# A change to a kernel

A Trainium2 kernel in raw Bass. Each change is traced through the code before it is run; then its result is given, and at the end why.

## The inputs

From the reference program:

~~~python
kernel_name = 'mk_prb_d2_jaxref_r8_c8ced8'
~~~

The reference program's inputs, by name, type and shape:

~~~text
L0_attn_x: float32 [2, 512, 256]
L0_attn_Wq: float32 [256, 128]
L0_attn_Wk: float32 [256, 128]
L0_attn_Wkg1: float32 [256, 16]
L0_attn_Wkg2: float32 [16, 128]
L0_attn_bkg2: float32 [128]
L0_attn_Wv: float32 [256, 256]
L0_attn_Wg: float32 [256, 256]
L0_attn_bg: float32 [256]
L0_attn_Wo: float32 [256, 256]
L0_attn_ln1_w: float32 [256]
L0_attn_ln2_w: float32 [256]
L0_attn_W1: float32 [256, 704]
L0_attn_W3: float32 [256, 704]
L0_attn_W2: float32 [704, 256]
L0_ffn_w_gate_up: float32 [2048, 256]
L0_ffn_w_proj: float32 [256, 1024]
L1_attn_w_qkv: float32 [256, 768]
L1_attn_b_qkv: float32 [768]
L1_attn_w_out: float32 [256, 256]
L1_attn_b_out: float32 [256]
L1_ffn_Wq: float32 [256, 256]
L1_ffn_Wk: float32 [256, 256]
L1_ffn_Wv: float32 [256, 256]
L1_ffn_Wo: float32 [256, 256]
L1_ffn_w_ln1: float32 [256]
L1_ffn_w_ln2: float32 [256]
L1_ffn_Wr: float32 [8, 256]
L1_ffn_Wg: float32 [8, 512, 256]
L1_ffn_Wu: float32 [8, 512, 256]
L1_ffn_Wd: float32 [8, 256, 512]
~~~

## The kernel

This version passes the check below. Parts that the changes do not touch are left out, as marked.

~~~python
import math
import numpy as np
import concourse.bass as bass
from concourse import mybir
from concourse.alu_op_type import AluOpType as ALU
F32 = mybir.dt.float32
F32R = mybir.dt.float32r
BF16 = mybir.dt.bfloat16
I32 = mybir.dt.int32
U32 = mybir.dt.uint32
ACT = mybir.ActivationFunctionType
AX = mybir.AxisListType
P = 128
# ... lines 14 to 16 left out
NC = 2
TPC = CH // P
NT = NC * TPC
H = 16
# ... lines 21 to 58 left out
class Tally:
    def __init__(self, sem, order):
        self.sem, self.order, self.n = sem, order, 0
    def tick(self, key):
        self.n += 1
        known = self.order.setdefault(key, self.n)
        assert known == self.n, (key, known, self.n)
        return self.sem, 1
    def upto(self, key):
        return self.sem, self.order.get(key, 1)
def build(nc, orders, w_pack, t_pack, c_pack, r_pack, e_pack, vec_pack, bias_pack, blank_pack, x_in, out):
    from contextlib import ExitStack
    ctx = ExitStack()
    with ctx:
# ... lines 73 to 95 left out
        identb = sb("identb", [P], BF16)
# ... lines 97 to 137 left out
        m1, _ = plan([("w1h", [2, SWH], F32R), ("w1l", [2, SWH], F32R), ("w3h", [2, SWH], F32R),
                      ("w3l", [2, SWH], F32R)], ffw_at)
        qka_at = o
        m2, o = plan([("QT", [NC * CH], F32), ("KT", [NC * CH], F32), ("AT", [NC * CH], F32)], o)
        m3, _ = plan([("w2h", [6, D], F32R), ("w2l", [6, D], F32R)], qka_at)
# ... lines 143 to 151 left out
        m7, _ = plan([("fixed", [CH], F32), ("fh", [2, CH], F32R), ("fl", [2, CH], F32R)], o)
# ... lines 153 to 160 left out
        qkv_w, _ = plan([("qkv0h", [2 * 768], F32R), ("qkv0l", [2 * 768], F32R), ("qkv1h", [2 * 768], F32R),
                         ("qkv1l", [2 * 768], F32R)], slot_at[1])
# ... lines 163 to 170 left out
        l1a, _ = plan([("P3", [2, 3, 4, CH], BF16)], o)
        l1c, o2 = plan([("qkt", [3, CH], F32), ("rr", [2, CH], F32), ("rt", [2, 4, 4, 8], F32), ("P3c", [4, CH], BF16)], mlp_at)
        p3x, _ = plan([("P3x", [2, 4, CH], BF16)], xa_at)
        wo_w, _ = plan([("wo0h", [512], F32R), ("wo0l", [512], F32R), ("wo1h", [512], F32R), ("wo1l", [512], F32R),
                        ("wrh", [256], F32R), ("wrl", [256], F32R)], x1_at)
# ... lines 176 to 182 left out
        moe, _ = plan([("wall", [NE * EW], F32)], region + 4608)
        m, _ = plan([("xga", [XGA, ROW], F32)], region + 103424)
# ... lines 185 to 193 left out
        m, _ = plan([("ys", [NYS, D], F32)], xa_at)
        moe.update(m)
        m, _ = plan([("A3h", [KC, CH], F32R), ("A3l", [KC, CH], F32R)], region + 4608)
# ... lines 197 to 226 left out
        banks = [ctx.enter_context(nc.psum_tensor(f"bank{i}", [P, CH], F32)) for i in range(8)]
# ... lines 228 to 231 left out
        s_stg = [sem(f"stage{i}_loaded") for i in range(NSTG)]
# ... lines 233 to 312 left out
        bhid = tally("block_hidden")
        bht = tally("block_hidden_turned")
        by = tally("block_result")
        units = [("ff", c) for c in range(NC)] + [("sw", c) for c in range(NC)]
        steps, first = [], {}
        for u in units:
            first[u] = len(steps)
            n = FF_STEPS if u[0] == "ff" else 6
            steps += [(u, m, n) for m in range(n)]
        def steps_of(u):
            return [s for s in range(len(steps)) if steps[s][0] == u]
        FF = [s for c in range(NC) for s in steps_of(("ff", c))]
        SWS = [s for c in range(NC) for s in steps_of(("sw", c))]
        LAG = 2
        PN = [0, 2, 1, 3]
        def branch(n):
            return 1 - n // 2, n % 2
        def tile(u):
            a, c = branch(PN[u // TPC])
            return a, c, c * TPC + u % TPC
        PIECES = [0, 4, 8, 10, 1, 5, 2, 6, 9, 11, 3, 7]
        N_GLA = NC * H
        def x_bank(c, v, k):
            if c == 0:
                return (2 if v == "x1" else 4) + k
            return 4 + k
        def p_bank(c, j):
            return ((0, 1, 2, 4, 5, 6, 7, 3), (4, 5, 5, 4, 5, 4, 5, 4))[c][j]
        VALUE = [0, 2, 4, 6, 1, 3, 5, 7]
        def readout(i):
            return L0["QS"][:, i % 8, :] if i % 8 < 2 else QSX[:, i % 8 - 2, :]
        ff_slot = {6 + int(1.5 * s): s for s in FF}
        later = {10: [("ot", 0, 0)], 18: [("ot", 0, 1)], 34: [("ot", 1, 1)]}
        TERN_BANKS = (3, 6, 7)
        pj = lambda c, *js: [("proj", c, j) for j in js]
        low_at = lambda c, *js: [("low", c, j) for j in js]
        tr = lambda c, v, *ks: [("tr", c, v, k) for k in ks]
        PROLOGUE = [("norm", 0, 0), ("norm", 0, 1)] + tr(0, "x1", 0, 1) + [("cast",), ("norm", 1, "stat")] + pj(0, 0)
        PROLOGUE += [("norm", 1, "guess"), ("norm", 1, "newton")] + pj(0, 1, 7) + [("z", 0)] + pj(0, 2) + [("e1", 0)] + pj(0, 3)
        PROLOGUE += [("sp", 0)] + low_at(0, 3) + pj(0, 4) + [("norm", 1, 1)] + pj(0, 5, 6)
        PROLOGUE += [("ternA", PIECES[0]), ("ternA", PIECES[1])]
        timed = []
        def put(slot, *items):
            timed.extend((slot, it) for it in items)
        for i in range(N_GLA):
            put(i, ("rep", i), ("upd", i), ("scan", i), ("read", i))
        RED_SLOT = [6, 10, 14, 18, 22, 26, 30, 33]
        for g in range(N_GLA // 4):
            put(RED_SLOT[g], ("red", g))
        for n, p in enumerate(PIECES):
            put(max(n - 1, 0), ("tern", p, 0))
            put(n, ("tern", p, 1))
            put(n + 1, ("tern", p, 2))
            if n >= 2:
                put(n - 2, ("ternA", p))
        put(0, *low_at(0, 4, 5, 6), *tr(1, "x1", 0))
        put(1, *tr(1, "x1", 1))
        put(2, *pj(1, 0))
        put(3, *pj(1, 1))
        put(4, *pj(1, 7, 2))
        put(5, ("z", 1))
        put(6, ("e1", 1))
        put(7, ("sp", 1))
        put(5, *pj(1, 3))
        for t in range(TPC):
            put(2 * t + 1, ("xn", t))
        put(6, *pj(1, 4), *low_at(1, 3))
        put(7, *pj(1, 5), *low_at(1, 4))
        put(8, *pj(1, 6), *low_at(1, 5))
        put(9, *low_at(1, 6), *tr(0, "xt", 0))
        put(10, *tr(0, "xt", 1), *tr(1, "xt", 0))
        put(11, *tr(1, "xt", 1))
        SILU_SLOT = [8, 9, 10, 11]
        for c in range(NC):
            for pr in range(2):
                put(SILU_SLOT[2 * c + pr], ("silug", c, pr))
        FF_SLOT = [12, 13, 14, 15, 16, 17, 18, 19, 21, 22, 23, 24, 25, 26, 27, 28]
        OUT_SLOT = [14, 15, 16, 17, 18, 19, 20, 21, 23, 24, 25, 26, 27, 28, 29, 30]
        for s in FF:
            put(FF_SLOT[s], ("in", s), ("hm", s), ("fl", s))
# ... lines 393 to 398 stand in the diff
        W2_SLOT = [34, 34, 34]
        for j in range(3):
            put(W2_SLOT[j], ("w", "w2", j))
        put(11, ("ot", 0, 0))
        put(19, ("ot", 0, 1))
        put(19, ("otok", 0, 0))
        put(20, ("otok", 0, 1))
        GN_SLOT = [21, 24, 25]
        for n in range(3):
            put(GN_SLOT[n], ("gn", 0, n + 1))
        for pr in range(2):
            put(21 + pr, ("gate", 0, pr))
        put(27, ("ot", 1, 0))
        put(26, ("got", 0, 0))
        put(27, ("got", 0, 1))
        put(28, ("wo", 0, 0))
        put(29, ("wo", 0, 1))
        put(32, ("rms", 0, 0), ("rms", 0, 1))
        put(33, ("xat", 0, 0), ("xat", 0, 1))
        put(33, ("ot", 1, 1))
        SW_AT = 35
        TAIL = [[("otok", 1, 0)], [("otok", 1, 1)], [("gate", 1, 0), ("gate", 1, 1)], [("gn", 1, 1)], [("gn", 1, 2)], [("gn", 1, 3)],
                [("got", 1, 0)], [("got", 1, 1)],
                [("wo", 1, 0)], [("wo", 1, 1)], [("rms", 1, 0), ("rms", 1, 1)], [("xat", 1, 0)], [("xat", 1, 1)],
                [("ln", 0, 1)], [("l1", 0, "x1", 0), ("l1", 0, "x1", 1)]]
        TAIL_AT = [0, 0, 0, 0, 1, 1, 2, 2, 3, 3, 3, 4, 4, 9, 10]
        for x, at_ in zip(TAIL, TAIL_AT):
            put(SW_AT + at_, *x)
        SW_OUT = [2, 3, 4, 5, 6, 7, 8, 9, 10, 11, 12, 13]
        for i, s in enumerate(SWS):
            put(SW_AT + i, ("in", s), ("hm", s), ("qkvw", i))
            put(SW_AT + SW_OUT[i], ("out", s))
        SWO_AT = [8, 8, 12]
        put(SW_AT + SWO_AT[0], ("swout", 0))
        put(SW_AT + SWO_AT[1], ("ln", 0, 0))
        put(SW_AT + SWO_AT[2], ("l1", 0, "xt", 0), ("l1", 0, "xt", 1))
        LATE = {"PE": {}, "ACT": {"hm": 1}, "POOL": {"hm": 1, "read": 1, "ss": 1},
                "DVE": {"upd": 1, "scan": 1, "tern": 1, "hm": 1, "fl": 1, "tr": 1, "proj": 1, "otok": 1, "wo": 1, "ss": 1, "ssx": 1, "got": 1, "xat": 1}}
        RANK = {"PE": ("rep", "in", "tern", "red", "out"), "ACT": ("in", "hm", "ternA"),
                "POOL": ("read", "tern", "hm"), "DVE": ("first", "tern0", "hm", "upd", "tern", "scan")}
        def order_of(engine):
            def place(entry):
                slot, it = entry
                late = LATE[engine].get(it[0], 0) if slot < SW_AT or it[0] == "hm" else 0
                op = it[0]
                if engine == "DVE" and op == "tern" and it[2] == 0:
                    op = "tern0"
                if engine == "DVE" and slot < SW_AT and (op == "ss" or it == ("rms", 0, 0)):
                    op = "first"
                if engine == "DVE" and it in (("upd", 0), ("scan", 0), ("upd", 1), ("scan", 1)):
                    late = 0
                if engine == "PE" and it == ("rep", 1):
                    slot = 0
                rank = RANK[engine].index(op) if op in RANK[engine] else len(RANK[engine])
                return slot + late, rank
            return PROLOGUE + [it for _, it in sorted(timed, key=place)] + ORDER
        ORDER = []
        NORM_1 = [("ln", 1, 0), ("ln", 1, 1), ("l1", 1, "x1", 0), ("l1", 1, "x1", 1), ("l1", 1, "xt", 0), ("l1", 1, "xt", 1)]
        beside = {}
        for x, at_ in zip(NORM_1, [1, 3, 5, 5, 6, 7]):
            beside.setdefault(at_, []).append(x)
        N_TILES = 2 * NT
        ORDER += [("xb", 0), ("ones", 0), ("swout", 1)]
        for u in range(N_TILES + 3):
            if u < N_TILES:
                ORDER.append(("qk", u))
            if 0 <= u - 2 < N_TILES:
                ORDER.append(("feat", u - 2))
            if 0 <= u - 3 < N_TILES:
                ORDER.append(("mid", u - 3))
            ORDER += beside.get(u, [])
        ORDER += [("xb", 1), ("w", "wo1"), ("w", "wr"), ("w", "wo0")]
        ST_LAG = 8
        N_HEADS = 4 * H
        QUADS = N_HEADS // 4
        CHAIN_AT = [0, 1, 2, 3, 4, 5, 6, 7, 8, 9, 10, 12, 12, 13]
        after = {}
        for n in range(4):
            a, c = branch(n)
            at0 = H * n + 21
# ... lines 479 to 524 left out
        def spare(c, i, op="otok"):
            return i if c == 1 else 4 + i if op == "xat" else 3
# ... lines 527 to 536 left out
        def mlp_banks(s):
            if steps[s][0][0] == "ff":
# ... lines 539 to 544 left out
        def rows_part(i):
            return [i < e for _b, e in XG_PARTS].index(True)
# ... lines 547 to 555 left out
        def _(sp):
# ... lines 557 to 581 left out
            sp.dma_start(spread(sorted_rows), spread(blank_pack)).then_inc(s_blank, 16)
            for j in range(n0, LAST_JOB["qkv0"] + 1):
                load(j)
            sp.wait_ge(*y.upto(SWS[-1]))
            sp.dma_start(L1["route"][:], r_pack).then_inc(s_route, 16)
            def write_pieces(at_):
                sp.wait_ge(*p_l.upto(4 * at_ + 3))
                for pc in range(3):
                    sp.dma_start(pieces[PN[at_], :, pc].rearrange("b p t -> p b t"), part_rows(at_, pc))\
                        .then_inc(s_pw[PN[at_]], 16)
            def ones_rows(slot):
                sp.dma_start(stacks[slot][1][96:99, :, :], L1["ones_row"][0:3, :].unsqueeze(1).broadcast_to([3, H, CH]))\
                    .then_inc(s_ones[slot], 16)
            sp.wait_ge(*ones_set.upto("row"))
            ones_rows(0)
            write_pieces(0)
            sp.wait_ge(s_pw[0], 48)
            for j in range(3):
                stack(sp, 0, 0, j)
            write_pieces(1)
            for j in range(3):
                stack(sp, 0, 1, j)
            write_pieces(2)
            write_pieces(3)
            sp.wait_ge(*mm.upto(("v", N_TILES // 2 - 1)))
            ones_rows(1)
            for j in range(LAST_JOB["qkv0"] + 1, len(JOBS)):
                load(j)
            for it in ORDER:
                if it[0] == "stk":
                    _, n, half, j, g = it
                    sp.wait_ge(*mm.upto(("s", g, 2)))
                    sp.wait_ge(s_pw[n], 48)
                    if n >= 2 and j == 0:
                        sp.wait_ge(*mm.upto(("st", H * (n - 2) + 8 * half + 7, 2)))
                    stack(sp, n, half, j)
            def expert_weights(k):
                if k == 0:
                    sp.wait_ge(*placed.upto("owner"))
                    sp.wait_ge(*mm.upto(("st", 3 * H - 1, 2)))
                elif k == EARLY:
                    sp.wait_ge(*pv.upto(QUADS - 1))
                elif k == NE - EARLY:
                    sp.wait_ge(*mm.upto(("wout", 3, 1)))
                e0 = sp.value_load(L1["load_i"][0:1, k:k + 1], min_val=0, max_val=(NE - 1) * P)
                at_ = (k + EARLY) % NE * EW
                sp.dma_start(wall[:, at_:at_ + EW], e_pack[bass.ds(e0, P), :]).then_inc(s_wb[k], 16)
            def sorted_part(j):
                b0, b1 = XG_PARTS[j]
                src = sorted_rows[b0 * P:b1 * P, :].rearrange("(b p) d -> p b d", p=P)
                dst = (rows[:], moe["xga"][:], moe["xgc"][:])[j]
                sp.dma_start(dst, src).then_inc(s_xg[j], 16)
            def residual_rows(c):
                for pr in range(2):
                    sp.wait_ge(*dproj.upto(("wout", 2 + c, pr)))
                sp.dma_start(out[c].rearrange("(t p) d -> p t d", p=P), X[:, c * TPC:(c + 1) * TPC, :]).then_inc(s_fill, 16)
            for k in range(2):
                expert_weights(k)
            for j in range(2):
                sp.wait_ge(s_put[j], 16 * NT)
            sorted_part(0)
            residual_rows(0)
            for k in range(2, EARLY):
                expert_weights(k)
            for k in range(EARLY, NE):
                expert_weights(k)
            sp.wait_ge(*w_split.upto(len(JOBS) - 1))
            sp.wait_ge(*mm.upto(("wout", 3, 1)))
            residual_rows(1)
            sorted_part(1)
            sorted_part(2)
            for i in range(NYS):
                sp.wait_ge(s_res[i], 16 * ((BLOCKS - 1 - i) // NYS + 1))
        @block.tensor
        def _(pe):
            held = {}
            place_of = []
            def read_place(i):
                place_of.append(pe.value_load(L1["place_i"][0:1, i:i + 1], min_val=0, max_val=(NE - 1) * EW))
            def claim(b, who, key):
# ... lines 662 to 667 stand in the diff
                return last
            def product(outap, terms, start=True, stop=True, **kw):
                n = len(terms)
                for i, (a, b_) in enumerate(terms):
                    last = nc.tensor.matmul(outap, a, b_, start=start and i == 0, stop=stop and i == n - 1, **kw)
                return last
            def feature(b, w, n, col, M, xh, xl, c):
                h_, l_ = wv(Wh[w], n), wv(Wl[w], n)
                cs = slice(c * CH, (c + 1) * CH)
                terms = []
                for k in range(KC):
                    terms += [(h_[:, k, col:col + M], xh[:, k, cs]), (h_[:, k, col:col + M], xl[:, k, cs]),
                              (l_[:, k, col:col + M], xh[:, k, cs])]
                return product(banks[b][0:M, :], terms)
            def token(outap, w, n, col, N, xh, xl, t, **kw):
                h_, l_ = wv(Wh[w], n), wv(Wl[w], n)
                ts = slice(t * P, (t + 1) * P)
                terms = []
                for k in range(KC):
                    terms += [(xh[:, k, ts], h_[:, k, col:col + N]), (xh[:, k, ts], l_[:, k, col:col + N]),
                              (xl[:, k, ts], h_[:, k, col:col + N])]
                return product(outap, terms, **kw)
            def wait_w(name):
                pe.wait_ge(*w_split.upto(LAST_JOB[name]))
            pe.wait_ge(s_const, CONSTS)
            def rows_to_features(c, v, k):
                src = XA if v == "x1" else XN
                pe.wait_ge(*(xn_pool if c else xn_ready).upto((0, c, v)))
                b, key = x_bank(c, v, k), (v, 0, c, k)
                claim(b, lo, key)
                transposes(b, lambda t: src[:, c * TPC + t, k * P:(k + 1) * P]).then_inc(*mm.tick(key))
            def project(c, j):
                if j == 0:
                    for k in range(KC):
                        pe.wait_ge(*lo.upto(("x1", 0, c, k)))
                b = p_bank(c, j)
                if j < 5:
                    w, n, col, who, key = [("kg1", P, 0, lo, ("kg", 0, c)), ("q", P, 0, proj, ("q", c)), ("k", P, 0, proj if c else dproj, ("k", c)),
                                           ("v", D, 0, lo, ("v", 0, c, 0, 1)), ("v", D, P, lo, ("v", 0, c, 1, 1))][j]
                    wait_w(w)
                    claim(b, who, key)
                    feature(b, w, n, col, P, X1h, X1l, c).then_inc(*mm.tick(key[0:4]))
                elif j < 7:
                    pr = j - 5
                    wait_w("g")
                    claim(b, dproj, ("g", c, pr))
                    for i in range(2):
                        last = token(banks[b][:, i * D:(i + 1) * D], "g", D, 0, D, X1h, X1l, c * TPC + 2 * pr + i)
                    last.then_inc(*mm.tick(("g", c, pr)))
                else:
                    wait_w("kg2")
                    pe.wait_ge(*lo.upto(("kg", 0, c)))
                    claim(b, decay, ("z", c))
                    product(banks[b][:], [(Wh["kg2"][:], L0["KGh"][:]), (Wh["kg2"][:], L0["KGl"][:]),
                                          (Wl["kg2"][:], L0["KGh"][:])]).then_inc(*mm.tick(("z", c)))
            def ternary(p, stage):
                i = PIECES.index(p)
                ab, scl, over = L0["ab"][:, i % 4, :], L0["scl"][:, i % 2, :], L0["over"][:, i % 2, :]
                same_group, minus_half = L0["grp"][:, 0, :], L0["grp"][:, 1, :]
                b = TERN_BANKS[stage]
                claim(b, (t_scl, t_sgn, t_put)[stage], p)
                if stage == 0:
                    pe.wait_ge(*t_abs.upto((p, 0)))
# ... lines 731 to 736 stand in the diff
                else:
                    pe.wait_ge(*t_over.upto(p))
                    nc.tensor.matmul(banks[b][:], identb[:], ab, start=True, stop=False)
                    last = nc.tensor.matmul(banks[b][:], identb[:], over, start=False, stop=True)
                last.then_inc(*mm.tick(("tern", p, stage)))
# ... lines 742 to 747 stand in the diff
                    if kind == "ff":
                        if c == 0:
                            pe.wait_ge(*t_put.upto(m // 2 + (0 if gate else 4)))
                        col = (0 if gate else 1024) + m * P
                        terms = [(L0["wgu"][:, k, col:col + P], x[:, k, cs]) for k in range(KC) for x in (XTh, XTl)]
                        product(banks[b][:], terms).then_inc(*mm.tick(key))
                    else:
                        feature(b, "w1" if gate else "w3", SWH, SWO[m], SW[m], X1h, X1l, c).then_inc(*mm.tick(key))
            def mlp_out(s, yb):
                u, m, n = steps[s]
# ... lines 758 to 763 stand in the diff
                M = SW[m] if kind == "sw" else P
                if kind == "ff":
                    if c == 0:
                        for rt in range(2):
                            pe.wait_ge(*t_put.upto(8 + 2 * rt + m // 4))
                else:
                    wh, wl = Wh["w2"][0:M, m, :], Wl["w2"][0:M, m, :]
                for t in range(TPC):
                    if kind == "ff":
                        terms = [(part[:, s % 2, t * P:(t + 1) * P], L0["wpr"][:, m, :]) for part in (L0["fh"], L0["fl"])]
                    else:
                        a_h, a_l = ah[0:M, r, t * P:(t + 1) * P], al[0:M, r, t * P:(t + 1) * P]
                        terms = [(a_h, wh), (a_l, wh), (a_h, wl)]
                    last = product(banks[yb + t // 2][:, t % 2 * D:(t % 2 + 1) * D], terms,
                                   start=m == 0 and t % 2 == 0, stop=m == n - 1, skip_group_check=True)
                last.then_inc(*y.tick(s))
            def square_sums(c):
                pe.wait_ge(*accr.upto(FF_STEPS * (c + 1) - 1))
                claim(3, var, ("ff", c))
                for t in range(TPC):
                    last = nc.tensor.matmul(banks[3][:, t:t + 1], L0["acc"][:, c, t * P:(t + 1) * P], one[:, 0:1],
                                            start=t == 0, stop=True, skip_group_check=True)
                last.then_inc(*mm.tick(("ss", c)))
            def to_tokens(c, pr):
                pe.wait_ge(*ot_copied.upto((c, 1)))
                b = spare(c, pr)
                claim(b, g_sq, (c, pr))
                pe.wait_ge(s_centre, 16)
                for i in range(2):
                    t = 2 * pr + i
                    last = product(banks[b][:, i * D:(i + 1) * D],
                                   [(L0["OT"][:, k, t * P:(t + 1) * P], L0["wf"][:, 0, k * D:(k + 1) * D]) for k in range(KC)])
                last.then_inc(*mm.tick(("otok", c, pr)))
            def replicate(i):
                c, d = i // H, i % H
                if d % 8 == 0:
                    pe.wait_ge(*lo.upto(("v", 0, c, d // 8, 1)))
                claim(d % 2, sc, i)
                cs = slice(c * CH, (c + 1) * CH)
                v = VALUE[d % 8]
# ... lines 804 to 809 stand in the diff
                    claim(2, ot_copied, (c, half))
                for j in range(4):
                    i = 4 * g + j
                    o = (7 - VALUE[i % 8]) * H + 32 * j
                    last = nc.tensor.matmul(banks[2][32 * j:32 * j + 32, :], L0["selt"][:, o:o + 32], readout(i),
# ... lines 815 to 822 stand in the diff
                a, c, t = tile(u)
                xh, xl = ((XTh, XTl), (X1h, X1l))[a]
                wait_w(f"qkv{a}")
                if u % TPC == 0:
                    for k in range(KC):
                        pe.wait_ge(*lo.upto((("xt", "x1")[a], 1, c, k)))
                claim(u % 2, dproj if a == 0 else qk_act, ("qkt", u))
                token(banks[u % 2][:], f"qkv{a}", 768, 0, 512, xh, xl, t).then_inc(*mm.tick(("qk", u)))
                b = 6 + u // 2 % 2
                if u % 2 == 0:
                    claim(b, v_ready, u // 2)
                last = token(banks[b][:, u % 2 * D:(u % 2 + 1) * D], f"qkv{a}", 768, 512, D, xh, xl, t)
                if u % 2 == 1:
                    last.then_inc(*mm.tick(("v", u // 2)))
            def to_feature(u):
                pe.wait_ge(*(rotated if tile(u)[0] == 0 else qk_act).upto(("qkt", u)))
                b = 4 + u % 2
                claim(b, p_r, u)
                transposes(b, lambda q: L1["qkt"][:, u % 3, q * P:(q + 1) * P]).then_inc(*mm.tick(("qkT", u)))
            S_GROUPS = [(2, (1,)), (1, (0, 2)), (0, (3,))]
            T_GROUPS = [(3, (0,)), (4, (1, 3)), (5, (2,))]
            def scores(g):
                n, h = g // H, g % H
                if h % 8 == 0:
                    pe.wait_ge(s_stack[n % 2][h // 8], 12 * 16 * (n // 2 + 1))
                Q, K = stacks[n % 2]
                for i_, (b, tiles) in enumerate(S_GROUPS):
                    claim(b, mx, (g, i_))
                    o = 0
                    for i in tiles:
                        w = (i + 1) * P
                        nc.tensor.matmul(banks[b][:, o:o + w], Q[0:96, h, i * P:(i + 1) * P], K[0:96, h, 0:w],
                                         start=True, stop=False)
                        last = nc.tensor.matmul(banks[b][:, o + w - P:o + w], identb[:], maskb[:], start=False, stop=True)
                        o += w
                    last.then_inc(*mm.tick(("s", g, i_)))
            def maxima_rows(q):
                pe.wait_ge(*mxp.upto(q))
                claim(7, mT_ready, q)
                bb = banks[7][:].bitcast(BF16)
                for t in range(TPC):
                    last = nc.tensor.transpose(bb[0:12, t * P:(t + 1) * P], L1["mtok"][:, t, :], identb[:])
                last.then_inc(*mm.tick(("mT", q)))
            def scores_t(g):
                n, h = g // H, g % H
                if h == 0:
                    pe.wait_ge(s_ones[n % 2], 16)
                if h % 4 == 0:
                    pe.wait_ge(s_mrow[g // 4 % 2], 48 * (g // 8 + 1))
                Q, K = stacks[n % 2]
                for i_, (b, tiles) in enumerate(T_GROUPS):
                    claim(b, ex, (g, i_))
                    o = 0
                    for j in tiles:
                        w = (4 - j) * P
                        nc.tensor.matmul(banks[b][:, o:o + w], K[0:99, h, j * P:(j + 1) * P], Q[0:99, h, j * P:CH],
                                         start=True, stop=False)
                        last = nc.tensor.matmul(banks[b][:, o:o + P], maskb[:], identb[:], start=False, stop=True)
                        o += w
                    last.then_inc(*mm.tick(("st", g, i_)))
            PT_AT = [0, 512, 1024, 896]
            def attend(q, j):
                n = q // 4
                a, c = branch(n)
                if j == 0:
                    if q == 0:
                        pe.wait_ge(*ones_set.upto("v"))
                    for pr in range(2):
                        pe.wait_ge(*v_ready.upto(2 * PN.index(n) + pr))
                    for i_ in range(3):
                        pe.wait_ge(*ex.upto((4 * q + 3, i_)))
                    claim(6, o_sb, q)
                w = (4 - j) * P
                for hh in range(4):
                    pt = L1["PTa" if q % 2 == 0 else "PTb"]
                    last = nc.tensor.matmul(banks[6][32 * hh:32 * hh + 17, j * P:CH],
                                            L1[f"Va{a}"][:, c * TPC + j, 4 * (q % 4) + hh, :],
                                            pt[:, hh, PT_AT[j]:PT_AT[j] + w], start=j == 0, stop=j == 3,
                                            skip_group_check=True)
                if j == 3:
# ... lines 903 to 938 left out
            for it in order_of("PE"):
# ... lines 940 to 952 left out
                elif op == "in":
                    if it[1] in SWS and steps[it[1]][1] == 0:
                        c = steps[it[1]][0][1]
                        for k in range(KC):
                            pe.wait_ge(*lo.upto(("xat", 0, c, k)))
# ... lines 958 to 971 left out
                elif op in ("got", "xat"):
# ... lines 973 to 1047 left out
                    nc.tensor.matmul(banks[7][:, 0:NE * NT], ones_m, L1["before"][:], start=False, stop=True,
                                     skip_group_check=True)
# ... lines 1050 to 1063 left out
        def _(act):
# ... lines 1065 to 1067 left out
            def high(dst, b, key, scale=None, M=P):
                act.wait_ge(*mm.upto(key))
# ... lines 1070 to 1074 left out
                ins.then_inc(*hi.tick(key))
# ... lines 1076 to 1101 left out
            def absolute(p):
                i = PIECES.index(p)
# ... lines 1104 to 1109 left out
            def mlp_gate(s, gb):
                (kind, c), m, n = steps[s]
                M = SW[m] if kind == "sw" else P
                act.wait_ge(*mm.upto(("gate", s)))
# ... lines 1114 to 1116 left out
            def mlp_high(s):
# ... lines 1118 to 1120 left out
                if kind == "sw":
                    if s >= FF[-1] + 4:
# ... lines 1123 to 1167 left out
            for it in order_of("ACT"):
# ... lines 1169 to 1178 left out
                elif op == "cast":
                    nc.scalar.copy(identb[:], ident[:]).then_inc(*setup.tick("identb"))
# ... lines 1181 to 1208 left out
                elif op == "w" and it[1] in ("w1", "w3", "w2"):
                    if it[1] == "w2":
                        act.wait_ge(*red.upto(N_GLA // 4 - 1))
                    else:
                        act.wait_ge(*mm.upto(("up", FF[-1])))
                        act.wait_ge(*y.upto(FF[-3]))
# ... lines 1215 to 1228 left out
                elif op == "otok":
                    _, c, pr = it
                    act.wait_ge(*mm.upto(("otok", c, pr)))
                    if c == 1:
                        for k in range(KC):
                            act.wait_ge(*mm.upto(("xat", 0, 0, k)))
# ... lines 1235 to 1237 left out
                elif op in ("got", "xat"):
# ... lines 1239 to 1321 left out
        def _(dve):
# ... lines 1323 to 1384 left out
            def low(dst, b, hi_t, key, scale=None):
                dve.wait_ge(*hi.upto(key))
# ... lines 1387 to 1390 left out
                ins.then_inc(*lo.tick(key))
# ... lines 1392 to 1406 left out
            def gate_rows(c, pr):
                dve.wait_ge(*mm.upto(("g", c, pr)))
                t0 = c * TPC + 2 * pr
                nc.vector.tensor_tensor(XA[:, t0:t0 + 2, :], banks[p_bank(c, 5 + pr)][:].rearrange("p (t d) -> p t d", t=2),
                                        bias[:, 0:D].unsqueeze(1).broadcast_to([P, 2, D]), ALU.add)\
                    .then_inc(*dproj.tick(("g", c, pr)))
            def ternary(p, stage):
                i = PIECES.index(p)
                bank = banks[TERN_BANKS[stage]]
                scl, digit = L0["scl"][:, i % 2, :], L0["tern"][:, i % 2, :]
                dve.wait_ge(*mm.upto(("tern", p, stage)))
                if stage == 0:
# ... lines 1419 to 1422 left out
                elif stage == 1:
# ... lines 1424 to 1435 left out
            def mlp(s, ub):
# ... lines 1437 to 1442 left out
                if s >= 3 and steps[s - 3][0][0] == "ff":
# ... lines 1444 to 1454 left out
            def ff_squares(c):
                dve.wait_ge(*mm.upto(("ss", c)))
                nc.vector.tensor_scalar(small[:, 0, 0:TPC], banks[3][:, 0:TPC], 1.0 / 1024, EPS_F32, ALU.mult, ALU.add)\
                    .then_inc(*var.tick(("ff", c)))
                dve.wait_ge(*var.upto(("ff", c)))
            def ff_out(c):
                u = ("ff", c)
                r = small[:, 1, 0:TPC]
                dve.wait_ge(*inv.upto(("ff", c)))
# ... lines 1464 to 1482 left out
            def group_norm(c, stage):
# ... lines 1484 to 1486 left out
                wide = lambda s_: s_.rearrange("p (t h) -> p t h", h=H).unsqueeze(2).broadcast_to([P, TPC, HD, H])
                if stage == 1:
# ... lines 1489 to 1491 left out
                elif stage == 2:
# ... lines 1493 to 1497 left out
            def rms_squares(key):
                v = small[:, 0, 0:TPC]
                link(nc.vector.tensor_tensor(v, mv[:, :, 0], mv[:, :, 0], ALU.mult))
                nc.vector.scalar_tensor_tensor(v, v, EPS, mv[:, :, 1], ALU.add, ALU.add).then_inc(*var.tick(key))
                dve.wait_ge(*var.upto(key))
            def rms_scale(c, dst, key):
# ... lines 1504 to 1509 left out
                ins.then_inc(*tok.tick((key, c)))
# ... lines 1511 to 1585 left out
            def att_rows(q):
# ... lines 1587 to 1597 left out
                nc.vector.tensor_tensor(dst, v[:, :, :, 0:HD], rc.unsqueeze(3).broadcast_to([P, TPC, 4, HD]), ALU.mult)\
# ... lines 1599 to 1623 left out
            def router_weights(c):
# ... lines 1625 to 1630 left out
                for j in range(2):
                    tell(nc.vector.tensor_tensor(L1["hot"][:, j, :, ts], iota8[:].unsqueeze(2).broadcast_to([P, NE, TPC]),
                                                 L1["choice"][:, ts, j].unsqueeze(1).broadcast_to([P, NE, TPC]), ALU.is_equal))
# ... lines 1634 to 1642 left out
                nc.vector.tensor_tensor(before, upto_, both, ALU.subtract).then_inc(*mixed.tick("before"))
                nc.vector.tensor_copy(rows[:, :, D], L1["share"][:, 0, :]).then_inc(*share_set.tick(0))
            def place_rows():
# ... lines 1646 to 1657 left out
                link(nc.vector.scalar_tensor_tensor(pos, start.unsqueeze(2).broadcast_to([P, NE, NT]), float(P),
# ... lines 1659 to 1665 left out
            def place_owners():
                nb, cum = L1["counts"][:, 1, :], L1["counts"][:, 2, :]
                tell(nc.vector.tensor_tensor(L1["within"][:], cum.unsqueeze(1).broadcast_to([P, BLOCKS, NE]),
                                             block_no.unsqueeze(2).broadcast_to([P, BLOCKS, NE]), ALU.is_le))
# ... lines 1670 to 1673 left out
                link(nc.vector.tensor_tensor(L1["within"][:], L1["within"][:], used.unsqueeze(1).broadcast_to([P, BLOCKS, NE]), ALU.mult))
                tell(nc.vector.tensor_tensor(order, upto_, used, ALU.subtract))
                link(nc.vector.tensor_reduce(L1["places"][:, 0, :], L1["within"][:], AX.X, ALU.add))
                tell(nc.vector.tensor_tensor(L1["by_rank"][:], order.unsqueeze(1).broadcast_to([P, NE, NE]),
                                             iota8[:].unsqueeze(2).broadcast_to([P, NE, NE]), ALU.is_equal))
# ... lines 1679 to 1681 left out
                link(nc.vector.tensor_tensor(L1["by_rank"][:], L1["by_rank"][:], row.unsqueeze(1).broadcast_to([P, NE, NE]), ALU.mult))
# ... lines 1683 to 1687 left out
            for it in order_of("DVE"):
                op = it[0]
                if op == "norm":
                    _, c, stage = it
                    if stage in (0, "stat"):
                        dve.wait_ge(s_x[c], 16)
                    if stage == 1 and c == 0:
                        norm_rows(0, c)
                    elif stage != 1:
                        norm_stats(0, c, stage or None)
# ... lines 1698 to 1731 left out
                elif op in ("got", "xat"):
# ... lines 1733 to 1742 left out
                elif op == "rms":
# ... lines 1744 to 1749 left out
                    else:
                        rms_scale(c, L0["cen"], "xat")
# ... lines 1752 to 1838 left out
        def _(pool):
# ... lines 1840 to 1858 left out
            def inverse_roots(key, n):
                pool.wait_ge(*var.upto(key))
                nc.gpsimd.tensor_tensor(small[:, 1, 0:n], small[:, 0, 0:n], minus_half.broadcast_to([P, n]), ALU.pow).then_inc(*inv.tick(key))
# ... lines 1862 to 1875 left out
            def difference(p):
                i = PIECES.index(p)
# ... lines 1878 to 1906 left out
            def rotate(u):
                pool.wait_ge(*dproj.upto(("qkt", u)))
                qv = L1["qkt"][:, u % 3, :].rearrange("p (b r h) -> p b r h", r=HD, h=8)
                wide = lambda lo_, n_: rope[:, u % TPC, lo_:lo_ + n_].unsqueeze(1).unsqueeze(3).broadcast_to([P, 4, n_, 8])
# ... lines 1911 to 1918 left out
            for it in order_of("POOL"):
# ... lines 1920 to 1924 left out
                elif op == "ss":
                    inverse_roots(("ff", it[1]), TPC)
# ... lines 1927 to 1934 left out
                elif op == "gate":
# ... lines 1936 to 1955 left out
                elif op == "xb":
# ... lines 1957 to 1959 left out
                    nc.gpsimd.tensor_tensor(v, v, bias[:, 1024:1280].unsqueeze(1).broadcast_to([P, TPC, D]), ALU.add)\
# ... lines 1961 to 2008 left out
def pack_inputs(inp):
# ... lines 2010 to 2046 left out
    return w_pack, t_pack, e_pack, vec, np.ascontiguousarray(np.broadcast_to(b, (P, 1280)))
def constants(ln2):
# ... lines 2049 to 2058 left out
    iota = np.broadcast_to(np.arange(8, dtype=np.float32), (P, 8))
# ... lines 2060 to 2066 left out
    route = {"tri": r[:, None] < r[None, :], "ones": np.ones((P, P)),
             "carry": np.broadcast_to(np.arange(NE * NT) % NT > 0, (P, NE * NT)),
             "blocks": np.broadcast_to(np.arange(BLOCKS), (P, BLOCKS)), "ln2": np.broadcast_to(ln2, (P, D))}
# ... lines 2070 to 2093 left out
~~~

## The check

Each version is built for the chip and then run in the instruction-level simulator with its race detector on. The run must end, and the outputs must be finite and agree with the reference within bounds. A version can fail by a data race, a semaphore race, a deadlock, NaN or inf, wrong values, a read of memory that it has not written, or a refusal by the build. The simulator fills memory that was never written with NaN and refuses most reads of bytes that still belong to an earlier tile. The race detector takes semaphore waits and drains, with what follows from them, as order. Queue order serves between TensorE's matmuls and transposes, except in the row-tile case below; on another engine it does not order a compute instruction's write after an earlier compute instruction's read, whatever the distance. It also counts as data races, when nothing orders them, two engines on one PSUM bank and 32-partition quadrant, reads included; two matmuls from different row tiles of one tiling mode into one bank and quadrant; and two Pool instructions in which different Q7 cores both read or both write the same 16 partitions, the cores being counted from each operand's start partition. A wait on an engine's compute instruction covers its earlier compute instructions. Most reads of SBUF or PSUM bytes last written under another tensor's name are refused, padding included.

## Change 1, to the kernel above

~~~diff
--- before.py
+++ after.py
@@ -393,6 +393,7 @@
             put(OUT_SLOT[s], ("out", s))
         put(22, ("ss", 0), ("ssx", 0))
         put(34, ("ss", 1), ("ssx", 1))
+        WARM_UP = FF[FF_SLOT.index(24)]
         W_SLOT = [29, 30, 30, 31, 31, 32]
         for j in range(6):
             put(W_SLOT[j], ("w", ("w1", "w3")[j // 3], j % 3))
@@ -662,6 +663,11 @@
                 if b in held:
                     pe.wait_ge(*held[b][0].upto(held[b][1]))
                 held[b] = (who, key)
+            def keep_clock(b, n):
+                if b in held:
+                    pe.wait_ge(*held[b][0].upto(held[b][1]))
+                for _ in range(n):
+                    nc.tensor.matmul(banks[b][:], identb[:], identb[:].unsqueeze(1).broadcast_to([P, 4, P]), start=True, stop=True)
             def transposes(b, rows, n=TPC):
                 for t in range(n):
                     last = nc.tensor.transpose(banks[b][:, t * P:(t + 1) * P], rows(t), ident[:])
@@ -731,6 +737,8 @@
                     pe.wait_ge(*setup.upto("grp"))
                     last = nc.tensor.matmul(banks[b][:], same_group, ab, start=True, stop=True)
                 elif stage == 1:
+                    if i == 0:
+                        keep_clock(b, 10)
                     pe.wait_ge(*t_scl.upto(p))
                     nc.tensor.matmul(banks[b][:], identb[:], ab, start=True, stop=False)
                     last = nc.tensor.matmul(banks[b][:], minus_half, scl, start=False, stop=True)
@@ -742,6 +750,8 @@
             def mlp_in(s, gb, ub):
                 (kind, c), m, n = steps[s]
                 for b, gate, who in ((gb, True, sgr), (ub, False, hmr)):
+                    if s == WARM_UP and not gate:
+                        keep_clock(1, 12)
                     claim(b, who, s)
                     key = ("gate" if gate else "up", s)
                     cs = slice(c * CH, (c + 1) * CH)
@@ -758,6 +768,8 @@
                 kind, c = u
                 pe.wait_ge(*(flr if kind == "ff" else alr).upto(s))
                 if m == 0:
+                    if u == ("ff", 1):
+                        keep_clock(1, 24)
                     claim(yb, ydone, (u, 1))
                     claim(yb + 1, ydone, (u, 3))
                 r = s % 3
@@ -804,6 +816,8 @@
                 nc.tensor.matmul(banks[d % 2][:], L0["sel"][:, v % 4, :], L0["VT"][:, d // 8 * 2 + v // 4, cs], start=True, stop=True)\
                     .then_inc(*mm.tick(("rep", i)))
             def reduce(g):
+                if g == N_GLA // 4 - 1:
+                    keep_clock(0, 26)
                 pe.wait_ge(*qs.upto(4 * g + 3))
                 c, half = g // 4, g // 2 % 2
                 if g % 2 == 0:
@@ -815,8 +829,10 @@
                                             start=g % 2 == 0, stop=g % 2 == 1, skip_group_check=True)
                 last.then_inc(*red.tick(g))
             def split_rows(v, c, k, src, b):
+                key = (v, 0, c, k)
+                if (v, c, k) == ("xat", 1, 0):
+                    keep_clock(b, 12)
                 pe.wait_ge(*tok.upto((v, c)))
-                key = (v, 0, c, k)
                 claim(b, lo, key)
                 transposes(b, lambda t: src[:, t, k * P:(k + 1) * P]).then_inc(*mm.tick(key))
             def qk_project(u):
~~~

### Trace

1. Hunks in order.
   - Schedule: a Python constant `WARM_UP = FF[FF_SLOT.index(24)]`.
   - `keep_clock(b, n)`: waits on `held[b]` if present, then issues n bf16 matmuls of `identb` over all 512 columns of bank b. It has no increment and does not update `held`.
   - `ternary`, stage 1, `i == 0`: `keep_clock(b, 10)` with b = 6.
   - `mlp_in`: `keep_clock(1, 12)` before the up claim of step `WARM_UP`.
   - `mlp_out`: `keep_clock(1, 24)` at m = 0 of `("ff", 1)`.
   - `reduce`: `keep_clock(0, 26)` for g = 7.
   - `split_rows`: `key` moves up, and `keep_clock(b, 12)` runs for `("xat", 1, 0)` before the `tok` wait.

2. Constant. `FF_SLOT` is 12..19, then 21, 22, 23, 24, and so on. Value 24 is at index 11, so `WARM_UP` is FF step 11, chunk 1. `FF` holds 16 steps, so the index is in range. Nothing else reads the name except `mlp_in`.

3. Operands. `identb` is `sb("identb", [P], BF16)`, 128 x 128. As the stationary operand it has 128 columns. `identb[:].unsqueeze(1).broadcast_to([P, 4, P])` has 4 * 128 = 512 moving columns, step 0 on the middle dim. The output is 512 fp32 = 2 KiB, one bank. The Trainium skill limits a matmul output to one bank and the moving operand to 128 x 512, and both are met exactly. Both operands are bf16. Whether the builder compares a three-dim operand with a two-dim output by shape or by element count is not printed, so this does not carry the verdict. `start=True` on each matmul makes each one overwrite.

4. Who writes `identb`? ACT does: `nc.scalar.copy(identb[:], ident[:]).then_inc(*setup.tick("identb"))`, at `("cast",)` in the prologue. The first new reader is in `ternary` stage 1, two instructions before the existing reader `nc.tensor.matmul(banks[b][:], identb[:], ab, ...)`. Between the new reader and the old one stands `pe.wait_ge(*t_scl.upto(p))`. What PE already knows before it includes `t_abs` for piece 0 and `setup` at "grp", both waited in stage 0. The ternary preparation `("ternA", PIECES[0])` comes after `("cast",)` in `PROLOGUE`, and `RANK["ACT"]` lists `ternA`. If `t_abs` is incremented by ACT's `absolute`, a wait on it covers the earlier copy. The increment's line is left out, so this stays unproven but plausible.

5. `ternary`, piece 0. `claim` reads:
   `if b in held: pe.wait_ge(*held[b][0].upto(held[b][1]))`, then `held[b] = (who, key)`.
   In `ternary` the unchanged line `claim(b, (t_scl, t_sgn, t_put)[stage], p)` stands above the `if stage == 0` chain. For stage 1, p = `PIECES[0]` = 0, i = 0 and b = `TERN_BANKS[1]` = 6. The claim waits on bank 6's previous consumer, if any, and then sets `held[6] = (t_sgn, 0)`.

6. Next in program order is `keep_clock(6, 10)`. Its first lines are `if b in held: pe.wait_ge(*held[b][0].upto(held[b][1]))`. Key 6 is in `held`, put there one line earlier, so PE waits on `t_sgn.upto(0)`. `upto` returns `self.order.get(key, 1)`: for the first piece in the order that is 1, and 1 as well if the key were unknown. The semaphore must therefore reach at least 1.

7. Question: can `t_sgn` reach 1 before PE issues the piece's stage 1 matmuls? The consumer is DVE's `ternary(p, 1)`, which starts with `dve.wait_ge(*mm.upto(("tern", p, stage)))`, here `mm` of `("tern", 0, 1)`. That tick is made by PE's `last.then_inc(*mm.tick(("tern", p, stage)))`, which stands after `keep_clock` on the same in-order queue. The body holding the `t_sgn` increment (lines 1424 to 1435) is left out. Its role is nevertheless fixed by the claim: `t_sgn` is what says that bank 6 has been read, since the next stage 1 piece overwrites bank 6 on the strength of that wait. An increment that did not follow the reading of the stage 1 product would leave the bank unprotected in the version that passes.

8. Could an earlier piece supply the increment? `PIECES.index(p)` is 0, and the loop `put(n, ("tern", p, 1))` places piece 0 in slot 0, piece 4 in slot 1. The prologue has only `ternA` entries for PIECES[0] and PIECES[1], no `tern` entries. So no stage 1 product precedes this one, and the semaphore is 0.

9. The cycle: PE waits for `t_sgn` >= 1; that increment follows the reader of `("tern", 0, 1)`; that reader waits for `mm` at the tick of `("tern", 0, 1)`; PE makes that tick after its wait. No timing opens it. `i == 0` makes the call once, and once is enough, at slot 0. Every later PE instruction stands behind it.

10. `mlp_in`, step 11, slot 24. `keep_clock(1, 12)` names bank 1, not the bank of the coming claim. `rep` ranks before `in`, and rep 24 uses bank 0, so `held[1]` is `(sc, 23)`. Scan 23 on DVE is at slot 24 (late by 1), behind hm of step 10 and upd 23, whose products PE has already issued. The wait can be met, and rep 25 would make the same one.

11. `mlp_out`, step 8, slot 23. rep 23 has just been issued into bank 1, so `held[1] = (sc, 23)`. PE now waits for a scan one slot ahead on DVE. Before it on DVE stands hm of step 10, whose `in` is at PE slot 23 with a rank before `out`. No cycle appears in the printed ordering. The dummy results land after the scan's read.

12. `reduce(7)`, slot 33. The last even replicate is 30, so bank 0 holds `(sc, 30)` on the printed claims; scan 30 is at DVE slot 31. The call precedes the `qs` wait and any claim of bank 2, and nothing live in bank 0 is overwritten.

13. `split_rows("xat", 1, 0)`. `spare(1, 0)` gives bank 0. Here `keep_clock` comes before `claim(b, lo, key)`, so it waits on the previous holder, the same wait the claim makes. Moving `key` changes nothing. The contrast with step 5 is the whole fault: only in `ternary` has the claim already registered the future consumer.

14. Weighing. The self-wait of steps 5 to 9 happens on every schedule, in the first ternary piece, before any other new block runs. The shape question of step 3 would be a build refusal but rests on nothing printed; the `identb` order of step 4 looks covered, and PE never gets as far as reading it in `keep_clock`. The forecast is that PE stops at the `t_sgn` wait and the run deadlocks.

Verdict before the run: it deadlocks (chance of passing: 3 in 100).

### Result

The version deadlocked.

~~~text
DeadlockException: Deadlock detected!
simulate(): machine quiescent with 38 timeline(s) still parked — deadlock:
  core 0 I-10529: parked on SemWait { wait: SyncWait { sync_type: semaphore, id: 157, ant_name: Some("ternary_scale"), wait_mode: sem_ge_imm, wait_value: Some(2), wait_reg: None }, receive_overhead_ns: 35 }
  core 0 I-224: parked on SemWait { wait: SyncWait { sync_type: semaphore, id: 156, ant_name: Some("ternary_abs"), wait_mode: sem_ge_imm, wait_value: Some(8), wait_reg: None }, receive_overhead_ns: 0 }
  core 0 I-6131: parked on SemWait { wait: SyncWait { sync_type: semaphore, id: 144, ant_name: Some("products_done"), wait_mode: sem_ge_imm, wait_value: Some(16), wait_reg: None }, receive_overhead_ns: 8 }
  core 0 I-663: parked on SemWait { wait: SyncWait { sync_type: semaphore, id: 158, ant_name: Some("ternary_digits"), wait_mode: sem_ge_imm, wait_value: Some(1), wait_reg: None }, receive_overhead_ns: 29 }
[cut]
~~~

## Trying a fix

Steps 5 to 9 found it: the line parked on `ternary_digits` at 1 is the self-wait on `t_sgn`; the cut message's other printed waits likely follow. The call must precede `claim`, as in `split_rows`, so that it waits for bank 6's previous holder.

~~~diff
--- before.py
+++ after.py
@@ -732,4 +732,6 @@
                 same_group, minus_half = L0["grp"][:, 0, :], L0["grp"][:, 1, :]
                 b = TERN_BANKS[stage]
+                if stage == 1 and i == 0:
+                    keep_clock(b, 10)
                 claim(b, (t_scl, t_sgn, t_put)[stage], p)
                 if stage == 0:
@@ -738,6 +740,4 @@
                     last = nc.tensor.matmul(banks[b][:], same_group, ab, start=True, stop=True)
                 elif stage == 1:
-                    if i == 0:
-                        keep_clock(b, 10)
                     pe.wait_ge(*t_scl.upto(p))
                     nc.tensor.matmul(banks[b][:], identb[:], ab, start=True, stop=False)
~~~

Before the claim, `held[6]` names the `dproj` key of `("g", 0, 0)`, the wait that the passing version already makes, so no future consumer is awaited. The build has accepted the operand shapes. The main risk is `identb`, read before the `t_scl` wait; the earlier `t_abs` wait likely covers ACT's copy. The other four calls wait on earlier holders, but the run stopped before reaching them. Chance of passing: 88 in 100.

The patched version passed the check.

The pass confirms the cure: the ten matmuls stay and the self-wait is gone, with no order added, since `claim` repeats the wait; nothing of the change is given up. A chip was not tried. "The call must precede `claim`" is too strong: dummy matmuls without the helper's wait could follow it. Matching `ternary_digits` to `t_sgn`, and `t_abs` covering ACT's copy, rest on left-out lines.

## Why change 1 failed

The rule that decides the case is in the code: a wait must not count on an increment that the waiting engine's own later instruction has to enable. Before the change, `claim` protected these lines, because it waits for the old holder before it stores the new one, and nothing read `held` again before the product. The Trainium skill lists an unsatisfiable set of semaphore waits as a cause of hangs, so a chip would hang too (not run).

The trace in hindsight. The trace's forecast was right, by the real cause; steps 5 to 9 decided it. Two details are false, and neither bears on the verdict. In step 4: "The first new reader is in `ternary` stage 1, two instructions before the existing reader". `keep_clock` issues 10 matmuls and the `t_scl` wait follows, so the first new reader stands 11 instructions before the old one; only the tenth is two before. In step 12, "any claim of bank 2": `claim(2, ot_copied, (c, half))` stands under `if g % 2 == 0:`, so `reduce(7)` makes none, and `reduce(6)` has claimed the bank before it.

Step 7 rested on the left-out body that increments `t_sgn`; the message fits it. The operand shape of step 3 was settled by the first run, which got past the build. The patched version keeps the same matmuls, so its pass settles for the check the `identb` order of step 4 and the waits of steps 10 to 13.

To carry over. When a helper that waits on the registered holder of a bank is added beside a claim, check whether the claim has already replaced that holder with the consumer of the product still to be issued.
